# A change to a kernel

A Trainium2 kernel in raw Bass. Each change is traced through the code before it is run; then its result is given, and at the end why.

## The inputs

From the reference program:

~~~python
kernel_name = 'mk_decoder_postln_d2_seqx_r4_80c7e3'
~~~

The reference program's inputs, by name, type and shape:

~~~text
x: float32 [8, 256, 256]
ctx_1024: float32 [8, 120, 256]
L0_attn_kernel: float32 [3, 16, 256, 64]
L0_attn_WO: float32 [1, 1024, 256]
L0_xattn_Wq: float32 [256, 256]
L0_xattn_bq: float32 [256]
L0_xattn_Wk: float32 [256, 256]
L0_xattn_bk: float32 [256]
L0_xattn_Wv: float32 [256, 256]
L0_xattn_bv: float32 [256]
L0_xattn_Wo: float32 [256, 256]
L0_xattn_bo: float32 [256]
L0_ffn_w_gate: float32 [1024, 256]
L0_ffn_w_up: float32 [1024, 256]
L0_ffn_w_down: float32 [256, 1024]
L1_attn_ln1_g: float32 [256]
L1_attn_ln1_b: float32 [256]
L1_attn_ln2_g: float32 [256]
L1_attn_ln2_b: float32 [256]
L1_attn_Wq: float32 [256, 256]
L1_attn_bq: float32 [256]
L1_attn_Wk: float32 [256, 256]
L1_attn_bk: float32 [256]
L1_attn_Wv: float32 [256, 256]
L1_attn_bv: float32 [256]
L1_attn_Wi: float32 [256, 1]
L1_attn_bi: float32 [1]
L1_attn_Wf: float32 [256, 1]
L1_attn_bf: float32 [1]
L1_attn_Wo: float32 [256, 256]
L1_attn_bo: float32 [256]
L1_attn_W1: float32 [256, 768]
L1_attn_b1: float32 [768]
L1_attn_W2: float32 [768, 256]
L1_attn_b2: float32 [256]
L1_xattn_Wq: float32 [256, 256]
L1_xattn_bq: float32 [256]
L1_xattn_Wk1: float32 [256, 256]
L1_xattn_bk1: float32 [256]
L1_xattn_Wk2: float32 [256, 256]
L1_xattn_bk2: float32 [256]
L1_xattn_Wv1: float32 [256, 256]
L1_xattn_bv1: float32 [256]
L1_xattn_Wv2: float32 [256, 256]
L1_xattn_bv2: float32 [256]
L1_xattn_Wo: float32 [256, 256]
L1_xattn_bo: float32 [256]
L1_xattn_g0: float32 [256]
L1_xattn_beta0: float32 [256]
L1_xattn_g1: float32 [256]
L1_xattn_beta1: float32 [256]
L1_ffn_cn_w1: float32 [256, 256]
L1_ffn_cn_b1: float32 [256]
L1_ffn_cn_w2: float32 [256, 128]
L1_ffn_cn_b2: float32 [128]
L1_ffn_cn_w3: float32 [128, 64]
L1_ffn_cn_b3: float32 [64]
L1_ffn_cn_w4: float32 [64, 1]
L1_ffn_cn_b4: float32 [1]
L1_ffn_gc_w1: float32 [256, 128]
L1_ffn_gc_b1: float32 [128]
L1_ffn_gc_w2: float32 [128, 64]
L1_ffn_gc_b2: float32 [64]
L1_ffn_gc_w3: float32 [64, 1]
L1_ffn_gc_b3: float32 [1]
L1_ffn_adaptive_range: float32 [1]
~~~

## The kernel

This version passes the check below. Parts that the changes do not touch are left out, as marked.

~~~python
from contextlib import ExitStack
import concourse.bass as bass
from concourse import mybir
ALU = mybir.AluOpType
ACT = mybir.ActivationFunctionType
AX = mybir.AxisListType
F32 = mybir.dt.float32
BF16 = mybir.dt.bfloat16
P = 128
EPS = 1e-5
MAGIC = 12582912.0
COL_NAMES = ["L0_xattn_bq", "L0_xattn_bk", "L1_attn_ln1_g", "L1_attn_ln1_b", "L1_attn_ln2_g",
             "L1_attn_ln2_b", "L1_attn_b1", "L1_xattn_bq", "L1_xattn_bk1", "L1_xattn_bk2",
             "L1_xattn_g0", "L1_xattn_beta0", "L1_ffn_cn_b1", "L1_ffn_cn_b2", "L1_ffn_gc_b1"]
ROW_NAMES = ["L0_xattn_bv", "L0_xattn_bo", "L1_attn_bv", "L1_attn_bo", "L1_attn_b2",
# ... lines 16 to 18 left out
class Signal:
    def __init__(self, sem, per, before=0, stride=1):
        self.sem, self.per, self.before, self.stride = sem, per, before, stride
    def at(self, it, k):
        return it * self.per + self.before + self.stride * (k - 1) + 1
# ... lines 24 to 32 stand in the diff
    NB = 2
    NI = B // NB
    T = NB * S // P
    TS = S // P
# ... lines 37 to 43 stand in the diff
    G3 = I["L1_ffn_cn_w3"].shape[1]
    CYCLES = 3
    STEPS = (((0, 0),), ((1, 0), (0, 1)), ((1, 1), (0, 2)), ((1, 2),))
    NC = NB * M
    W0 = 1.0 / (DH0 * DH0 * H)
    with ExitStack() as es:
        def sb(name, shape, dt=F32):
            return es.enter_context(nc.sbuf_tensor(name, shape, dt))
        def signal(name, per=1):
            return Signal(es.enter_context(nc.semaphore(name)), per)
        def signals(name, steps, each=1):
            sem = es.enter_context(nc.semaphore(name))
            return {n: Signal(sem, each * len(steps), each * i) for i, n in enumerate(steps)}
# ... lines 57 to 59 left out
        PS = es.enter_context(nc.psum_tensor("PS", [P, 8, 512], F32))
        def bank(n):
            return PS[:, n, :]
        def bank16(n):
            return PS[:, n, :].bitcast(BF16)
# ... lines 65 to 67 left out
        SCORE_1 = (3, 4, 5, 6)
        MLP_OUT = (2, 1)
# ... lines 70 to 76 stand in the diff
        ident16 = sb("ident16", [P, P], BF16)
        upto = sb("upto", [P, S])
# ... lines 79 to 88 left out
        def view(room, first, parts, shape, dt=F32):
            n = 1
            for d in shape:
                n *= d
            words = n if dt == F32 else n // 2
            flat = room[0:parts, first:first + words]
            flat = flat if dt == F32 else flat.bitcast(dt)
            names = ["abcde"[i] for i in range(len(shape))]
            return flat.rearrange("p (%s) -> p %s" % (" ".join(names), " ".join(names)),
                                  **dict(zip(names[1:], shape[1:])))
# ... lines 99 to 102 left out
        xw_names = ["Wq", "Wk", "Wv", "Wo"]
        x0w = {n: sb("x0T" + n, [P, KD, D]) for n in xw_names}
        wg16 = sb("wg16", [P, KD, F0], BF16)
        wu16 = sb("wu16", [P, KD, F0], BF16)
        wd16 = sb("wd16", [P, C0, D], BF16)
        late = sb("late", [P, 8192])
# ... lines 109 to 120 left out
        cols = sb("cols", [P, I["cols"].shape[1]])
# ... lines 122 to 128 left out
        rows = sb("rows", [P, len(ROW_NAMES), D])
# ... lines 130 to 135 left out
        reach7 = sb("reach7", [P, 1])
        w_mean = sb("w_mean", [P, 3])
# ... lines 138 to 144 stand in the diff
        xs["m"] = xs["z0"] = xs["z1"] = xs["1"]
        xs["4"] = xs["2"]
        xs["3"], xs["h"], xs["5"] = (view(r, 0, P, [T, D]) for r in (x3_room, xh_room, x5_room))
# ... lines 148 to 154 stand in the diff
        v0 = view(work, V, P, [T, H * DH0])
        q0 = view(work, Q, P, [J, N])
        k0 = view(work, K, P, [J, NB, S])
        e0 = view(work, E, P, [2, TS, 2, S])
        e0t = view(work, E + 2048, P, [2, 2, TS, S])
# ... lines 160 to 163 left out
        ctxt = sb("ctxt", [P, KD, NC])
# ... lines 165 to 170 left out
        ex = view(work, K + 1024, P, [2, HC, M])
        maxx = sb("maxx", [P, 2, HC])
        ext = view(work, K + 2944, M, [2, HC, S])
# ... lines 174 to 181 left out
        minus_magic = sb("minus_magic", [P, 1])
# ... lines 183 to 242 left out
        gsum = sb("gsum", [P, KD, NB])
        gh1 = sb("gh1", [P, NB])
# ... lines 245 to 255 stand in the diff
        filled = signal("filled")
# ... lines 257 to 275 stand in the diff
        TAIL = {"z0": (10, 2), "z1": (11, 3), "5": (13, 2)}
        EARLY = {"1": (0, 1), "2": (2, 1), "3": (4, 1), "m": (6, 1), "4": (8, 1)}
# ... lines 278 to 284 left out
        q0_done, q0_kept = signal("q0_done", J), signal("q0_kept", J)
        k0_done, k0_kept = signal("k0_done", J), signal("k0_kept", J)
# ... lines 287 to 297 stand in the diff
        v1_done, v1_kept = signal("v1_done", 2), signal("v1_kept", 2)
        UX = NB * KD * TS
        qx_done, qx_kept = signal("qx_done", NB), signal("qx_kept", NB)
        sx_done, mx_done, dx_done, px_done = (signal(n, UX) for n in ("sx_done", "mx_done", "dx_done", "px_done"))
        tx_done, tx_kept = signal("tx_done", UX), signal("tx_kept", UX)
# ... lines 303 to 328 left out
        GX = NB * KD
# ... lines 330 to 332 left out
        o1_kept = signal("o1_kept", GX)
# ... lines 334 to 349 left out
        coef_kept, coef_crossed, coef_ready, x5_scaled = signal_rounds("coef_steps", ("kept", "crossed", "ready", "x5 scaled"), NB)
# ... lines 351 to 354 left out
        N_CONST = 13
        N_ZEROED = 1
# ... lines 357 to 384 stand in the diff
                                 I["L0_attn_kernel"][n, :, k * P:(k + 1) * P, :].rearrange("h p d -> p h d")
                                 ).then_inc(got["v0" if n == 2 else "qk0"].sem, 16)
            load_ctx(sp, 0)
            load_x(sp, 0)
            wo = I["L0_attn_WO"][0].rearrange("(d j e) m -> e d j m", j=J, e=2)
# ... lines 390 to 401 stand in the diff
                sp.dma_start(m_w[n][:, :, :], by_tile(I["L1_attn_" + n], KD)).then_inc(got["attn1"].sem, 16)
            sp.dma_start(w1[:, :, :], by_tile(I["L1_attn_W1"], KD)).then_inc(got["attn1"].sem, 16)
            sp.dma_start(w2[:, :, :], by_tile(I["L1_attn_W2"], C1)).then_inc(got["attn1"].sem, 16)
            for e, n in enumerate(("Wf", "Wi")):
                for k in range(KD):
                    sp.dma_start(wfi[:, k, e:e + 1], I["L1_attn_" + n][k * P:(k + 1) * P, :]).then_inc(got["attn1"].sem, 16)
            for n in ("Wq", "Wo"):
                sp.dma_start(c_w[n][:, :, :], by_tile(I["L1_xattn_" + n], KD)).then_inc(got["x1"].sem, 16)
            for t, n, k in ((n_w1, "cn_w1", KD), (n_w2, "cn_w2", KD), (g_w1, "gc_w1", KD)):
                sp.dma_start(t[:, :, :], by_tile(I["L1_ffn_" + n], k)).then_inc(got["ffn1"].sem, 16)
# ... lines 412 to 422 stand in the diff
        @blk.tensor
        def _(pe):
            def turn(it, name, src, b):
                for c in range(KD):
                    for ts in range(TS):
                        mm = pe.transpose(bank(TURN_BANK[name][b])[:, c * S + ts * P:c * S + (ts + 1) * P],
                                          src[:, TS * b + ts, c * P:(c + 1) * P], ident[:, :])
                mm.then_inc(turned[name].sem, 1)
            def turn_normed(it, name, src, b):
                pe.wait_ge(normed[{"x1": "1", "x4": "4"}.get(name, name)].sem, normed[{"x1": "1", "x4": "4"}.get(name, name)].at(it, b + 1))
# ... lines 433 to 446 left out
            def project_rows(it, lhs, weight, kc, width, t, n):
                for k in range(kc):
# ... lines 449 to 488 stand in the diff
                    mm = pe.matmul(bank(VALUE_FILL[n]), turned_x[:, k, t * P:(t + 1) * P],
                                   wv0[:, k, h * 512:(h + 1) * 512], start=(k == 0), stop=(k == KD - 1))
# ... lines 491 to 500 left out
            def keys0(it, j):
                if j == 0:
                    pe.wait_ge(q0_kept.sem, q0_kept.at(it, J))
                elif j == 4:
                    pe.wait_ge(p1_done.sem, p1_done.at(it - 1, GX * HC))
# ... lines 506 to 509 left out
                else:
                    pe.wait_ge(k0_kept.sem, k0_kept.at(it, min(j, 4)))
                for k in range(KD):
                    mm = pe.matmul(bank(KEY_FILL[j]), wk0[:, k, j * P:(j + 1) * P], turned_x[:, k, :],
                                   start=(k == 0), stop=(k == KD - 1))
                mm.then_inc(k0_done.sem, 1)
            def project_first():
# ... lines 517 to 523 stand in the diff
                    for k in range(KD):
                        mm = pe.matmul(bank(7 - n % 2), turned_x[:, k, t * P:(t + 1) * P],
                                       wv0[:, k, h * 512:(h + 1) * 512], start=(k == 0), stop=(k == KD - 1))
                    mm.then_inc(v0_done.sem, 1)
                pe.wait_ge(got["qk0"].sem, 16 * 2 * KD)
                for j in range(J):
                    if j < 2:
                        pe.wait_ge(v0_kept.sem, 2 * T - 1 + j)
                    else:
                        pe.wait_ge(q0_kept.sem, j - 1)
                    for k in range(KD):
                        mm = pe.matmul(bank(7 - j % 2), wq0[:, k, j * P:(j + 1) * P], turned_x[:, k, :],
                                       start=(k == 0), stop=(k == KD - 1))
                    mm.then_inc(q0_done.sem, 1)
                for j in range(J):
                    if j < 2:
                        pe.wait_ge(q0_kept.sem, J - 1 + j)
                    else:
                        pe.wait_ge(k0_kept.sem, j - 1)
                    for k in range(KD):
                        mm = pe.matmul(bank(7 - j % 2), wk0[:, k, j * P:(j + 1) * P], turned_x[:, k, :],
                                       start=(k == 0), stop=(k == KD - 1))
                    mm.then_inc(k0_done.sem, 1)
            def scores0(it, u, last=None):
                j, b = u // NB, u % NB
                if u == 0:
                    pe.wait_ge(q0_kept.sem, q0_kept.at(it, J))
                    pe.wait_ge(k0_kept.sem, k0_kept.at(it, J - 2))
# ... lines 552 to 556 left out
                if u == NB * (J - 2):
                    pe.wait_ge(k0_kept.sem, k0_kept.at(it, J))
                for st in range(TS):
                    for hh in range(2):
                        rows = slice(hh * DH0, (hh + 1) * DH0)
                        mm = pe.matmul(bank(2 * (u % 2) + hh)[:, st * S:(st + 1) * S],
                                       q0[rows, j, b * S + st * P:b * S + (st + 1) * P],
                                       k0[rows, j, b, :], start=True, stop=True)
                        if st == TS - 1:
                            mm.then_inc(s0_done.sem, 1)
            def turn0(it, u):
# ... lines 568 to 582 stand in the diff
                    pe.wait_ge(summed["out"].sem, summed["out"].at(last, NB))
                pe.wait_ge(t0_kept_v.sem, t0_kept_v.at(it, u + 1))
                pe.wait_ge(t0_kept_a.sem, t0_kept_a.at(it, u + 1))
# ... lines 586 to 596 left out
            def out0(it, t, lo, hi):
                if t == 0 and lo == 0:
                    if first_pass(it):
                        pe.wait_ge(got["o0"].sem, 16 * 2)
                    pe.wait_ge(p0_done.sem, p0_done.at(it, 2 * (U0 - 1)))
                if t == 0:
                    pe.wait_ge(o0_kept.sem, o0_kept.at(it, hi))
                for j in range(lo, hi):
                    mm = pe.matmul(bank(t // 2)[:, (t % 2) * D:(t % 2 + 1) * D], o0t[:, j, t * P:(t + 1) * P], wo0[:, j, :],
# ... lines 606 to 621 stand in the diff
                        mm = pe.matmul(bank(n)[:, c * NC:(c + 1) * NC], weight[:, k, c * P:(c + 1) * P], src[k],
                                       start=(k == 0), stop=(k == KD - 1))
                mm.then_inc(done.sem, 1)
            def context_token_major(n, weight, src, done):
                for b in range(NB):
                    for k in range(KD):
                        mm = pe.matmul(bank(n)[0:M, b * D:(b + 1) * D], src[k][:, b * M:(b + 1) * M], weight[:, k, :],
# ... lines 629 to 635 stand in the diff
                context_token_major(7, x0w["Wv"], [ctxt[:, k, :] for k in range(KD)], vx_done)
            def context1(it, kv):
                if first_pass(it) and kv == 0:
                    pe.wait_ge(got["ctx"].sem, 16 * 4)
# ... lines 640 to 648 left out
            def queries_x(it, b):
                pe.wait_ge(kept["x1"].sem, kept["x1"].at(it, b + 1))
                project_columns(x0w["Wq"], b, 4 + b, turned_a).then_inc(qx_done.sem, 1)
            def scores_x(it, n):
                b, c, st = n // 4, n // 2 % 2, n % 2
# ... lines 654 to 658 left out
                for g in range(2):
                    rows = slice(64 * g, 64 * (g + 1))
                    mm = pe.matmul(bank(SCORE_X[n % 2] + g)[:, 0:4 * M], qx[rows, c, b * S + st * P:b * S + (st + 1) * P],
                                   kxm[rows, n // 2 % 2, :, :], start=True, stop=True)
                mm.then_inc(sx_done.sem, 1)
            def turn_x(it, n):
                pe.wait_ge(px_done.sem, px_done.at(it, n + 1))
                if n > 0:
                    pe.wait_ge(tx_kept.sem, tx_kept.at(it, n))
# ... lines 668 to 674 stand in the diff
                pe.wait_ge(tx_kept.sem, tx_kept.at(it, 2 * m + 2))
                if m == 0:
                    pe.wait_ge(vx_kept.sem, vx_kept.at(it, 1))
# ... lines 678 to 688 left out
            def out_x(it, b):
                pe.wait_ge(ox_kept.sem, ox_kept.at(it, KD * (b + 1)))
                pe.wait_ge(dx_done.sem, dx_done.at(it, UX - 1))
                project_batch(it, oxt, x0w["Wo"], KD, b, TOKEN_X[b]).then_inc(yx_done.sem, 1)
# ... lines 693 to 699 left out
            def gate(it, t):
# ... lines 701 to 708 left out
            def up(it, t):
# ... lines 710 to 723 left out
            def down(it, t):
# ... lines 725 to 741 left out
                pe.wait_ge(got["x1"].sem, 16 * 2)
# ... lines 743 to 782 left out
            def mlp1(it, u):
                b, c0 = u // (C1 // 2), 2 * (u % (C1 // 2))
# ... lines 785 to 800 left out
                pe.wait_ge(kept["x4"].sem, kept["x4"].at(it, b + 1))
                project_columns(c_w["Wq"], b, QUERY_1[b], turned_a).then_inc(q1_done.sem, 1)
            def scores_1(it, n):
# ... lines 804 to 810 left out
                for kv in range(2):
                    for r in (n % HP, n % HP + 1):
                        rows = slice(32 * r, 32 * (r + 1))
# ... lines 814 to 839 left out
                pe.wait_ge(kept["c0"].sem, kept["c0"].at(it, b + 1))
# ... lines 841 to 862 left out
            def global_net_1(it, b, then):
                pe.wait_ge(kept["c0"].sem, kept["c0"].at(it, b + 1))
                if then is not None:
                    pe.wait_ge(k0_kept.sem, k0_kept.at(then, 5))
# ... lines 867 to 899 left out
            def turn_final(it, b, then=None):
# ... lines 901 to 903 left out
                if b == 0 and then is not None:
                    pe.wait_ge(k0_kept.sem, k0_kept.at(then, J - 2))
# ... lines 906 to 919 stand in the diff
                        keys0(it, J - 2)
                    if u + 1 < U0:
                        scores0(it, u + 1, last)
                    if last is not None and u == 0:
                        keys0(it, J - 1)
# ... lines 925 to 927 left out
                    if u in (U0 - 1, U0 + 1):
# ... lines 929 to 939 stand in the diff
                            pe.wait_ge(w_scaled.sem, 1)
# ... lines 941 to 951 stand in the diff
                turn_normed(it, "x1", xs["1"], 0)
# ... lines 953 to 974 left out
                if then is not None:
# ... lines 976 to 982 stand in the diff
                context1(it, 0)
                gate(it, 1)
# ... lines 985 to 987 left out
                up(it, 1)
# ... lines 989 to 1059 left out
            def one_pass(it, last=None, then=None):
# ... lines 1061 to 1063 left out
                if first_pass(it):
                    fold_norms()
                    pe.wait_ge(folded.sem, len(FOLDED))
                    pe.wait_ge(got["ffn1"].sem, 16 * 7)
                    pe.wait_ge(small_ready.sem, N_SMALL)
# ... lines 1069 to 1079 stand in the diff
                one_pass(it, last=it - 1, then=it + 1)
            one_pass(NI - 1, last=NI - 2)
            turn_final(NI - 1, 1)
        @blk.scalar
        def _(act):
            def keep(it, name, b, scale=None, bias=None):
                n = TURN_BANK[name][b]
                act.wait_ge(turned[name].sem, turned[name].at(it, b + 1))
# ... lines 1088 to 1093 left out
                op.then_inc(kept[name].sem, 1)
            def keep_queries(it, b, n, dst, bias, done, signal_kept):
                act.wait_ge(done.sem, done.at(it, b + 1))
                for c in range(KD):
# ... lines 1098 to 1114 stand in the diff
            def keep_q0(it, j):
                act.wait_ge(q0_done.sem, q0_done.at(it, j + 1))
                act.mul(q0[:, j, :], bank(7), W0).then_inc(q0_kept.sem, 1)
            def keep_k0(it, j):
                act.wait_ge(k0_done.sem, k0_done.at(it, j + 1))
                act.copy(k0[:, j, :, :].rearrange("p b s -> p (b s)"), bank(KEY_FILL[j])).then_inc(k0_kept.sem, 1)
            def keep_first():
                for n in range(2 * T):
                    act.wait_ge(v0_done.sem, n + 1)
                    act.copy(v0[:, n // 2, n % 2 * 512:(n % 2 + 1) * 512], bank(7 - n % 2)).then_inc(v0_kept.sem, 1)
# ... lines 1125 to 1127 left out
                for j in range(J):
                    act.wait_ge(k0_done.sem, j + 1)
                    act.copy(k0[:, j, :, :].rearrange("p b s -> p (b s)"), bank(7 - j % 2)).then_inc(k0_kept.sem, 1)
            def exp0(it, u):
# ... lines 1132 to 1145 stand in the diff
            def load_table(function):
                act.activation(table_probe[:, 0:1], minus_magic[:, 0:1], function, scale=0.0)
            def attn0(it, last=None):
                load_table(ACT.Exp)
                for u in range(U0 + 2):
                    if u < U0:
                        exp0(it, u)
                    if last is not None and u < 2:
                        keep_k0(it, J - 2 + u)
                    if u >= 2 and u % 2 == 1:
# ... lines 1156 to 1168 stand in the diff
                    act.activation(ex[:, n % 2, :, :], ex[:, n % 2, :, :], ACT.Exp).then_inc(px_done.sem, 1)
                keep(it, "x1", 0)
# ... lines 1171 to 1178 left out
                for n in range(UX):
                    if n + 1 < UX:
                        exp_x(n + 1)
                    m = n // 2
# ... lines 1183 to 1190 stand in the diff
                if then is not None:
                    keep_v0(then, 6)
                    keep_v0(then, 7)
            def ffn0(it, then=None):
# ... lines 1195 to 1199 left out
                def keep_hidden(t):
                    act.wait_ge(hq_turned.sem, hq_turned.at(it, t + 1))
                    act.copy(hqt[:, t % 2, :, :].rearrange("p c s -> p (c s)"), bank16(2)).then_inc(hq_kept.sem, 1)
# ... lines 1203 to 1246 left out
            def attn1(it, then=None):
# ... lines 1248 to 1269 left out
                def square(u):
                    b, c0 = u // (C1 // 2), 2 * (u % (C1 // 2))
# ... lines 1272 to 1274 left out
                for u in range(C1):
                    c0 = 2 * (u % (C1 // 2))
# ... lines 1277 to 1319 left out
            def coupled_ffn(it, then=None):
                def keep_c0(b):
                    n = TURN_BANK["c0"][b]
                    act.wait_ge(turned["c0"].sem, turned["c0"].at(it, b + 1))
# ... lines 1324 to 1326 left out
                    op.then_inc(kept["c0"].sem, 1)
                def gelu_1(r, b):
# ... lines 1329 to 1332 left out
                    for c in range(KD):
                        src = bank(HIDDEN[b])[:, c * S:(c + 1) * S] if r == 0 else z_now[:, b, c, :]
# ... lines 1335 to 1378 left out
            act.dma_start(cols[:, :], I["cols"]).then_inc(got["cols"].sem, 16)
            act.dma_start(n_b3[:, :], I["L1_ffn_cn_b3"].rearrange("(p c) -> p c", c=1)).then_inc(got["cols"].sem, 16)
            act.dma_start(g_b2[:, :], I["L1_ffn_gc_b2"].rearrange("(p c) -> p c", c=1)).then_inc(got["cols"].sem, 16)
            act.dma_start(rows[:, :, :], I["rows"].partition_broadcast(P)).then_inc(got["rows"].sem, 16)
            act.dma_start(scalars[:, :], I["scalars"].partition_broadcast(P)).then_inc(got["rows"].sem, 16)
            def one_pass(it, last=None, then=None):
# ... lines 1385 to 1387 left out
                if first_pass(it):
                    act.wait_ge(small_ready.sem, N_SMALL)
                attn1(it, then)
                cross1(it, then)
                coupled_ffn(it, then)
            act.wait_ge(got["cols"].sem, 16 * N_COLS)
            keep_first()
            one_pass(0, then=1)
            for it in range(1, NI - 1):
                one_pass(it, last=it - 1, then=it + 1)
            one_pass(NI - 1, last=NI - 2)
        @blk.vector
        def _(dve):
            def norm_stats(it, name, src, b):
                for t in range(TS * b, TS * b + TS):
                    op = dve.bn_stats(stat[:, t, :], src(t))
# ... lines 1404 to 1434 left out
            def sum_weight(i, n):
                if i == 0:
                    dve.wait_ge(got["ffn0"].sem, 16 * 3)
                dve.tensor_reduce(w_sum[:, i:i + 1], wn[n][:, :, :], AX.XY, ALU.add, apply_absolute_value=True
                                  ).then_inc(w_summed.sem, 1)
            def scale_weights():
                dve.wait_ge(w_totalled.sem, 1)
                dve.tensor_scalar(w_mean[:, :], bank(7)[:, 0:3], 1.0 / (F0 * D), 1e-5, ALU.mult, ALU.max).then_inc(w_scaled.sem, 1)
                dve.wait_ge(w_scaled.sem, 1)
                dve.reciprocal(w_scale[:, :], w_mean[:, :]).then_inc(w_scaled.sem, 1)
            def round_weight(i, n, step):
                flat = wn[n][:, :, :].rearrange("p a b -> p (a b)")
                if step == 0:
                    dve.wait_ge(w_scaled.sem, 2)
                    dve.tensor_scalar(flat, flat, w_scale[:, i:i + 1], MAGIC, ALU.mult, ALU.add).then_inc(w_rounding.sem, 1)
                elif step == 1:
                    dve.wait_ge(w_rounding.sem, 2 * i + 1)
# ... lines 1452 to 1462 stand in the diff
                    dve.tensor_reduce(nmax0[:, u % 2, hh, :], bank(2 * (u % 2) + hh).rearrange("p (t s) -> p t s", t=TS), AX.X, ALU.max,
                                      negate=True).then_inc(m0_done.sem, 1)
            def inverse0(it, u):
                dve.wait_ge(p0_done.sem, p0_done.at(it, 2 * (u + 1)))
                if u > 1:
# ... lines 1468 to 1475 stand in the diff
                    op = dve.tensor_tensor(v1[:, kv, b, :], bank(MLP_OUT[kv])[0:M, b * D:(b + 1) * D],
                                           row["L1_xattn_bv%d" % (kv + 1)][0:M, :], ALU.add)
                op.then_inc(v1_kept.sem, 1)
            def attn0(it, last=None, then=None):
                for u in range(U0 + 2):
                    if u + 1 < U0:
# ... lines 1482 to 1513 left out
                    if u == 8:
                        dve.wait_ge(vx_done.sem, vx_done.at(it, 1))
                        for b in range(NB):
                            op = dve.tensor_tensor(vxp[:, b, :, ::2, :],
# ... lines 1518 to 1525 stand in the diff
                    dve.wait_ge(y0_done.sem, y0_done.at(it, b + 1))
                    dve.tensor_tensor(pair(res, b), halfbank(0, b), pair(xa, b), ALU.add).then_inc(summed["1"].sem, 1)
# ... lines 1528 to 1853 left out
            def sum_out(it, b):
# ... lines 1855 to 1873 left out
                                                  in1=res[:, t, :], op0=ALU.mult, op1=ALU.add)
# ... lines 1875 to 1882 stand in the diff
            dve.wait_ge(got["rows"].sem, 16 * N_ROWS)
            for dst, src, f in ((half_b4, b4, 0.5), (half_gb3, gb3, 0.5), (reach3, reach, 0.3), (reach7, reach, 0.7)):
                dve.tensor_scalar(dst[:, :], src[:, :], f, None, ALU.mult).then_inc(small_ready.sem, 1)
# ... lines 1886 to 1903 left out
        def _(pool):
# ... lines 1905 to 1913 left out
            def fold_gains():
                pool.wait_ge(turned["x1"].sem, turned["x1"].at(0, NB))
# ... lines 1916 to 1987 left out
                pool.wait_ge(turned["x4"].sem, turned["x4"].at(it, NB))
# ... lines 1989 to 2028 left out
            pool.affine_select(out=upto[:, :], in_=upto[:, :], compare_op=ALU.is_ge, fill=0.0, base=0,
                               pattern=[[1, S]], channel_multiplier=-1).then_inc(const_ready.sem, 1)
            pool.affine_select(out=causal[:, :, :], in_=causal[:, :, :], compare_op=ALU.is_ge, fill=-1e9, base=0,
                               pattern=[[-P, TS], [1, S]], channel_multiplier=-1).then_inc(const_ready.sem, 1)
# ... lines 2033 to 2036 left out
            for m in (head_mask, head_mask16):
                pool.affine_select(out=m[:, :], in_=m[:, :], compare_op=ALU.is_ge, fill=0.0, base=DH - 1,
                                   pattern=[[DH, HC]], channel_multiplier=-1).then_inc(const_ready.sem, 1)
            pool.wait_ge(const_ready.sem, N_CONST - 3)
            for q, m in ((quarter_mask, head_mask), (quarter_mask16, head_mask16)):
                pool.tensor_tensor(q[:, :], m[:, 0:HC // 2], m[:, HC // 2:HC], ALU.add).then_inc(const_ready.sem, 1)
            pool.wait_ge(const_ready.sem, N_CONST - 1)
            pool.tensor_tensor(parity_mask16[:, :], quarter_mask16[:, 0:2], quarter_mask16[:, 2:4], ALU.add
                               ).then_inc(const_ready.sem, 1)
            pool.wait_ge(const_ready.sem, N_CONST)
# ... lines 2047 to 2052 left out
_INS = ["x", "ctx_1024", "L0_attn_kernel", "L0_attn_WO",
# ... lines 2054 to 2064 left out
def kernel(**inputs):
# ... lines 2066 to 2070 left out
    arrays, args = {}, {}
    host = {n: _np.asarray(inputs[n]) for n in _INS}
# ... lines 2073 to 2079 stand in the diff
    shape = inputs["x"].shape
    out = nc.dram_tensor("out_0_dram", shape, _mybir.dt.float32, kind="ExternalOutput").ap()
# ... lines 2082 to 2084 left out
~~~

## The check

Each version is built for the chip and then run in the instruction-level simulator with its race detector on. The run must end, and the outputs must be finite and agree with the reference within bounds. A version can fail by a data race, a semaphore race, a deadlock, NaN or inf, wrong values, a read of memory that it has not written, or a refusal by the build. The simulator fills memory that was never written with NaN and refuses most reads of bytes that still belong to an earlier tile.

## Change 1, to the kernel above

~~~diff
--- before.py
+++ after.py
@@ -24,9 +24,9 @@
 def first_pass(it):
     return isinstance(it, int) and it == 0
 def decoder(nc, I, out):
-    x, ctx_in = I["x"], I["ctx_1024"]
+    x = I["x"]
     B, S, D = x.shape
-    M = ctx_in.shape[1]
+    M = I["ctxT"].shape[2]
     H, DH0 = I["L0_attn_kernel"].shape[1], I["L0_attn_kernel"].shape[3]
     DH = D // H
     KD = D // P
@@ -37,7 +37,7 @@
     N = NB * S
     J = H * DH0 // P
     HC = P // DH
-    F0 = I["L0_ffn_w_gate"].shape[0]
+    F0 = I["L0_ffn_w_gate"].shape[1]
     F1 = I["L1_attn_W1"].shape[1]
     C0, C1 = F0 // P, F1 // P
     G2 = I["L1_ffn_cn_w2"].shape[1]
@@ -70,7 +70,7 @@
         QUERY_1 = (2, 0)
         BACK, OUT_1 = (0, 3), (1, 4)
         HIDDEN, TWISTED = (2, 6), (1, 0)
-        TURN_BANK = {"xa": (7, 7), "x1": (0, 1), "h": (0, 1), "m": (0, 1), "x4": (0, 1), "c0": (1, 0)}
+        TURN_BANK = {"x1": (0, 1), "h": (0, 1), "m": (0, 1), "x4": (0, 1), "c0": (1, 0)}
         VALUE_FILL = (7, 6, 7, 7, 7, 7, 7, 7)
         KEY_FILL = (7, 7, 7, 7, 5, 7, 5, 7)
         ident = sb("ident", [P, P])
@@ -138,7 +138,6 @@
         w_scale = sb("w_scale", [P, 3])
         w_sum = sb("w_sum", [P, 3])
         xa = sb("xa", [P, T, D])
-        ctx = sb("ctx", [M, NB, D])
         x3_room, xh_room, x5_room = sb("x3_room", [P, T * D]), sb("xh_room", [P, T * D]), sb("x5_room", [P, T * D])
         x1_room, x2_room = sb("x1_room", [P, T * D]), sb("x2_room", [P, T * D])
         xs = {"1": view(x1_room, 0, P, [T, D]), "2": view(x2_room, 0, P, [T, D])}
@@ -148,7 +147,6 @@
         y = xs["5"]
         res = sb("res", [P, T, D])
         turned_a = sb("turned_a", [P, KD, N])
-        x_t = view(x3_room, 0, P, [T, D])
         turned_x = sb("turned_x", [P, KD, N])
         V, Q, K, E, R = 0, 4096, 8192, 12288, 16384
         work = sb("work", [P, R + 2240])
@@ -245,11 +243,9 @@
         gh2w = view(work, R, G3, [NB, P])
         gth = sb("gth", [P, NB])
         base = sb("base", [P, NB])
-        x0n = {n: view(late, 6144 + 512 * i, P, [KD, D]) for i, n in enumerate(xw_names)}
-        wn = {"gate": view(late, 0, P, [C0, D]), "up": view(late, 2048, P, [C0, D]), "down": view(late, 4096, P, [KD, F0])}
-        wn16 = {n: view(r, 0, P, [2048], BF16) for n, r in zip(("gate", "up", "down"), (x1_room, xh_room, x5_room))}
-        x_in, xt_in = signal("x_in", 16), signal("xt_in", 16)
-        ctx_in_s = signal("ctx_in", 16)
+        wn = {"gate": view(late, 0, P, [KD, F0]), "up": view(late, 2048, P, [KD, F0]), "down": view(late, 4096, P, [C0, D])}
+        x_in, xt_in = signal("x_in", 16), signal("xt_in", 16 * NB)
+        ctx_in_s = signal("ctx_in", 16 * NB)
         got = {n: signal("got_" + n) for n in ("v0", "qk0", "o0", "x0", "ffn0", "ctx", "attn1", "x1", "ffn1",
                                                "cols", "rows")}
         out_sent = signal("out_sent", 16)
@@ -257,19 +253,14 @@
         const_ready = signal("const_ready")
         zeroed = signal("zeroed")
         small_ready = signal("small_ready")
-        prep_turned = signal("prep_turned")
-        prep_kept = signal("prep_kept")
         w_summed = signal("w_summed")
         w_totalled = signal("w_totalled")
         w_scaled = signal("w_scaled")
         w_rounding = signal("w_rounding")
         w_rounded = signal("w_rounded")
-        prep16_turned = signal("prep16_turned")
-        prep16_kept = signal("prep16_kept")
         signs_done = signal("signs_done")
         TURNS = ("x1", "h", "m", "x4", "c0")
         turned, kept = signals("turned", TURNS, NB), signals("turn_kept", TURNS, NB)
-        turned["xa"], kept["xa"] = signal("xa_turned", NB), signal("xa_kept", NB)
         def signals_at(name, steps, each, places):
             sem = es.enter_context(nc.semaphore(name))
             return {n: Signal(sem, each, *places[n]) for n in steps}
@@ -287,11 +278,10 @@
         U0 = J * NB
         s0_done, m0_done, p0_done = signal("s0_done", U0 * 2), signal("m0_done", U0 * 2), signal("p0_done", U0 * 2)
         i0_done, n0_done = signal("i0_done", U0), signal("n0_done", U0)
-        t0_done = signal("t0_done", 2 * U0)
+        t0_done = signal("t0_done", U0)
         t0_kept_v, t0_kept_a = signal("t0_kept_dve", U0), signal("t0_kept_act", U0)
         av0_done, o0_kept = signal("av0_done", U0), signal("o0_kept", J)
         y0_done = signal("y0_done", TS)
-        ctx_turned, ctx_kept = signal("ctx_turned"), signal("ctx_kept")
         kx_done, kx_kept, kxm_done = signal("kx_done"), signal("kx_kept"), signal("kxm_done", NB * KD)
         vx_done, vx_kept = signal("vx_done"), signal("vx_kept")
         k1_done, k1_kept, k1m_done = signal("k1_done", 2), signal("k1_kept", 2), signal("k1m_done", NB * KD)
@@ -357,28 +347,32 @@
         N_SMALL = 10
         N_COLS, N_ROWS = 3, 2
         blk = es.enter_context(nc.Block())
+        def half_of(tile, g):
+            return tile.rearrange("p h t (s e i) -> p (h t s) e i", e=2, i=64)[:, :, g, :]
         def by_tile(w, k):
             return w.rearrange("(k p) n -> p k n", k=k)
         def load_x(sp, it):
             if not first_pass(it):
                 sp.wait_ge(normed["1"].sem, normed["1"].at(it - 1, NB))
             sp.dma_start(xa[:, :, :], x[it * NB:(it + 1) * NB].rearrange("b (t p) d -> p (b t) d", p=P)).then_inc(x_in.sem, 16)
-        def load_x_to_turn(sp, it):
+        def load_turned_x(sp, it):
             if not first_pass(it):
-                sp.wait_ge(turned["xa"].sem, turned["xa"].at(it - 1, NB))
-            if not (isinstance(it, int) and it < 2):
-                sp.wait_ge(o1_kept.sem, o1_kept.at(it - 2, GX))
-            sp.dma_start(x_t[:, :, :], x[it * NB:(it + 1) * NB].rearrange("b (t p) d -> p (b t) d", p=P)).then_inc(xt_in.sem, 16)
+                sp.wait_ge(k0_done.sem, k0_done.at(it - 1, J))
+            for b in range(NB):
+                sp.dma_start(turned_x[:, :, b * S:(b + 1) * S], I["xT"][it * NB + b].rearrange("(k p) s -> p k s", p=P)
+                             ).then_inc(xt_in.sem, 16)
         def load_ctx(sp, it):
             if not first_pass(it):
-                sp.wait_ge(ctx_turned.sem, ctx_turned.per * it)
-            sp.dma_start(ctx[:, :, :], ctx_in[it * NB:(it + 1) * NB].rearrange("b m d -> m b d")).then_inc(ctx_in_s.sem, 16)
+                sp.wait_ge(k1_done.sem, k1_done.at(it - 1, 2))
+            for b in range(NB):
+                sp.dma_start(ctxt[:, :, b * M:(b + 1) * M], I["ctxT"][it * NB + b].rearrange("(k p) m -> p k m", p=P)
+                             ).then_inc(ctx_in_s.sem, 16)
         def store(sp, it):
             sp.wait_ge(normed["out"].sem, normed["out"].at(it, NB))
             sp.dma_start(out[it * NB:(it + 1) * NB].rearrange("b (t p) d -> p (b t) d", p=P), y[:, :, :]).then_inc(out_sent.sem, 16)
         @blk.sync
         def _(sp):
-            load_x_to_turn(sp, 0)
+            load_turned_x(sp, 0)
             for n, w in ((2, wv0), (0, wq0), (1, wk0)):
                 for k in range(KD):
                     sp.dma_start(w[:, k, :].rearrange("p (h d) -> p h d", h=H),
@@ -390,12 +384,11 @@
             for e in range(2):
                 sp.dma_start(wo0[e * DH0:(e + 1) * DH0, :, :], wo[e]).then_inc(got["o0"].sem, 16)
             for n in xw_names:
-                sp.dma_start(x0n[n][:, :, :], by_tile(I["L0_xattn_" + n], KD)).then_inc(got["x0"].sem, 16)
-            for n, k in (("gate", C0), ("up", C0), ("down", KD)):
+                sp.dma_start(x0w[n][:, :, :], by_tile(I["L0_xattn_" + n], KD)).then_inc(got["x0"].sem, 16)
+            for n, k in (("gate", KD), ("up", KD), ("down", C0)):
                 sp.dma_start(wn[n][:, :, :], by_tile(I["L0_ffn_w_" + n], k)).then_inc(got["ffn0"].sem, 16)
-            load_x_to_turn(sp, 1)
-            load_ctx(sp, 1)
-            sp.wait_ge(prep16_kept.sem, 6)
+            load_turned_x(sp, 1)
+            sp.wait_ge(w_rounded.sem, 3)
             for n in ("Wk1", "Wk2", "Wv1", "Wv2"):
                 sp.dma_start(c_w[n][:, :, :], by_tile(I["L1_xattn_" + n], KD)).then_inc(got["ctx"].sem, 16)
             for n in ("Wv", "Wo"):
@@ -412,11 +405,12 @@
             for t, n in ((n_w3, "cn_w3"), (n_w4, "cn_w4"), (g_w2, "gc_w2"), (g_w3, "gc_w3")):
                 sp.dma_start(t[:, :], I["L1_ffn_" + n]).then_inc(got["ffn1"].sem, 16)
             load_x(sp, 1)
+            load_ctx(sp, 1)
             for it in range(1, NI - 1):
-                load_x_to_turn(sp, it + 1)
+                load_turned_x(sp, it + 1)
                 store(sp, it - 1)
+                load_x(sp, it + 1)
                 load_ctx(sp, it + 1)
-                load_x(sp, it + 1)
             store(sp, NI - 2)
             store(sp, NI - 1)
             sp.wait_ge(out_sent.sem, 16 * NI)
@@ -449,40 +443,14 @@
                     mm = pe.matmul(bank(n)[:, (t % 2) * width:(t % 2 + 1) * width], lhs[:, k, t * P:(t + 1) * P],
                                    weight[:, k, :], start=(k == 0), stop=(k == kc - 1))
                 return mm
-            def turn_cross_weights():
-                pe.wait_ge(got["x0"].sem, 16 * len(xw_names))
-                for i, n in enumerate(xw_names):
-                    if i:
-                        pe.wait_ge(prep_kept.sem, i)
-                    for k in range(KD):
-                        for o in range(KD):
-                            mm = pe.transpose(bank(7)[:, k * D + o * P:k * D + (o + 1) * P],
-                                              x0n[n][:, o, k * P:(k + 1) * P], ident[:, :])
-                    mm.then_inc(prep_turned.sem, 1)
             def total_weights():
                 pe.wait_ge(w_summed.sem, 3)
-                pe.wait_ge(ctx_kept.sem, 1)
                 pe.matmul(bank(7)[:, 0:3], ones[:, :], w_sum[:, :], start=True, stop=True).then_inc(w_totalled.sem, 1)
-            def turn_ffn_weights():
-                for i, n in enumerate(("gate", "up", "down")):
-                    pe.wait_ge(w_rounded.sem, i + 1)
-                    for g in range(2):
-                        u = 2 * i + g
-                        if u >= 1:
-                            pe.wait_ge(prep16_kept.sem, u)
-                        for q in range(8):
-                            if n == "down":
-                                k, o = 4 * g + q // 2, q % 2
-                                src = wn16[n][:, o * F0 + k * P:o * F0 + (k + 1) * P]
-                            else:
-                                k, o = g, q
-                                src = wn16[n][:, o * D + k * P:o * D + (k + 1) * P]
-                            mm = pe.transpose(bank16(7)[:, q * P:(q + 1) * P], src, ident16[:, :])
-                        mm.then_inc(prep16_turned.sem, 1)
             def values0(it, n):
                 t, h = n // 2, n % 2
                 if n == 0:
-                    pe.wait_ge(kept["xa"].sem, kept["xa"].at(it, NB))
+                    pe.wait_ge(xt_in.sem, xt_in.at(it, 16 * NB))
+                    pe.wait_ge(vx_kept.sem, vx_kept.at(it - 1, 1))
                 elif n > 1:
                     pe.wait_ge(v0_kept.sem, v0_kept.at(it, n))
                 for k in range(KD):
@@ -517,7 +485,7 @@
                 pe.wait_ge(got["v0"].sem, 16 * KD)
                 for n in range(2 * T):
                     if n == 0:
-                        pe.wait_ge(kept["xa"].sem, NB)
+                        pe.wait_ge(xt_in.sem, 16 * NB)
                     elif n > 1:
                         pe.wait_ge(v0_kept.sem, n - 1)
                     t, h = n // 2, n % 2
@@ -568,15 +536,17 @@
                 pe.wait_ge(n0_done.sem, n0_done.at(it, u + 1))
                 if u == 0:
                     pe.wait_ge(k0_kept.sem, k0_kept.at(it, J - 1))
+                if u > 0:
+                    pe.wait_ge(t0_kept_v.sem, t0_kept_v.at(it, u))
+                    pe.wait_ge(t0_kept_a.sem, t0_kept_a.at(it, u))
                 for hh in range(2):
-                    read = (t0_kept_v, t0_kept_a)[hh]
-                    if u > 0:
-                        pe.wait_ge(read.sem, read.at(it, u))
                     for tt in range(TS):
                         for st in range(TS):
-                            mm = pe.transpose(bank(4 + hh)[:, tt * S + st * P:tt * S + (st + 1) * P],
-                                              e0[:, u % 2, st, hh, tt * P:(tt + 1) * P], ident[:, :])
-                    mm.then_inc(t0_done.sem, 1)
+                            for g in range(2):
+                                rows, place = slice(64 * g, 64 * (g + 1)), 64 * ((hh * TS + tt) * TS + st)
+                                mm = pe.transpose(bank(4 + g)[:, place:place + 64],
+                                                  e0[rows, u % 2, st, hh, tt * P:(tt + 1) * P], ident[rows, rows])
+                mm.then_inc(t0_done.sem, 1)
             def weigh0(it, u, last):
                 j, b = u // NB, u % NB
                 if u == 0 and last is not None:
@@ -606,16 +576,6 @@
                                    start=(j == 0), stop=(j == J - 1))
                 if t % 2 and hi == J:
                     mm.then_inc(y0_done.sem, 1)
-            def turn_context(it):
-                pe.wait_ge(ctx_in_s.sem, ctx_in_s.at(it, 16))
-                if first_pass(it):
-                    pe.wait_ge(prep_kept.sem, 4)
-                pe.wait_ge(k0_kept.sem, k0_kept.at(it, J))
-                for b in range(NB):
-                    for c in range(KD):
-                        mm = pe.transpose(bank(7)[:, c * NC + b * M:c * NC + (b + 1) * M], ctx[:, b, c * P:(c + 1) * P],
-                                          ident[0:M, 0:M])
-                mm.then_inc(ctx_turned.sem, 1)
             def context_feature_major(n, weight, src, done):
                 for c in range(KD):
                     for k in range(KD):
@@ -629,7 +589,10 @@
                                        start=(k == 0), stop=(k == KD - 1))
                 mm.then_inc(done.sem, 1)
             def context0_keys(it):
-                pe.wait_ge(ctx_kept.sem, ctx_kept.at(it, 1))
+                pe.wait_ge(ctx_in_s.sem, ctx_in_s.at(it, 16 * NB))
+                pe.wait_ge(k0_kept.sem, k0_kept.at(it, J))
+                if first_pass(it):
+                    pe.wait_ge(got["x0"].sem, 16 * len(xw_names))
                 context_feature_major(7, x0w["Wk"], [ctxt[:, k, :] for k in range(KD)], kx_done)
             def context0_values(it):
                 pe.wait_ge(kx_kept.sem, kx_kept.at(it, 1))
@@ -668,7 +631,9 @@
                 else:
                     pe.wait_ge(qx_kept.sem, qx_kept.at(it, NB))
                 for h in range(HC):
-                    mm = pe.transpose(bank(4 + h // 4)[0:M, (h % 4) * P:(h % 4 + 1) * P], ex[:, n % 2, h, :], ident[:, :])
+                    for g in range(2):
+                        rows = slice(64 * g, 64 * (g + 1))
+                        mm = pe.transpose(bank(4 + g)[0:M, h * 64:(h + 1) * 64], ex[rows, n % 2, h, :], ident[rows, rows])
                 mm.then_inc(tx_done.sem, 1)
             def weigh_x(it, m, then=None):
                 b, c = m // KD, m % KD
@@ -906,14 +871,6 @@
                 for ts in range(TS):
                     mm = pe.transpose(bank(n)[:, ts * P:(ts + 1) * P], mixed[:, b, ts * P:(ts + 1) * P], ident[:, :])
                 mm.then_inc(final_turned.sem, 1)
-            def turn_input(it, b):
-                if b == 0:
-                    pe.wait_ge(xt_in.sem, xt_in.at(it, 16))
-                    if not first_pass(it):
-                        pe.wait_ge(vx_kept.sem, vx_kept.at(it - 1, 1))
-                else:
-                    pe.wait_ge(kept["xa"].sem, kept["xa"].at(it, b))
-                turn(it, "xa", x_t, b)
             def attn0(it, last=None, then=None):
                 for u in range(U0 + 2):
                     if last is not None and u == 0:
@@ -929,11 +886,6 @@
                         out0(it, u - (U0 - 1), 0, J - 2)
                     if 1 <= u <= U0:
                         turn0(it, u - 1)
-                    if u == 2:
-                        if first_pass(it):
-                            turn_cross_weights()
-                    if u == 4:
-                        turn_context(it)
                     if u == 6:
                         if first_pass(it):
                             total_weights()
@@ -941,11 +893,6 @@
                         context0_keys(it)
                     if u == 8:
                         context0_values(it)
-                    if then is not None and u in (10, 11):
-                        turn_input(then, u - 10)
-                    if u == 14 and first_pass(it):
-                        pe.wait_ge(kept["xa"].sem, kept["xa"].at(1, NB))
-                        turn_ffn_weights()
                 for t in range(T):
                     out0(it, t, (J - 2, 0)[t % 2], J)
             def cross0(it, then=None):
@@ -976,7 +923,7 @@
                     values0(then, 7)
             def ffn0(it, then=None):
                 if first_pass(it):
-                    pe.wait_ge(prep16_kept.sem, 6)
+                    pe.wait_ge(w_rounded.sem, 3)
                 turn_quantized(it, 0)
                 gate(it, 0)
                 up(it, 0)
@@ -1069,11 +1016,9 @@
                 attn1(it, then)
                 cross1(it, then)
                 coupled_ffn(it, then)
+            project_first()
             pe.wait_ge(const_ready.sem, N_CONST)
             pe.wait_ge(zeroed.sem, N_ZEROED)
-            for b in range(NB):
-                turn_input(0, b)
-            project_first()
             scores0(0, 0)
             one_pass(0, then=1)
             for it in range(1, NI - 1):
@@ -1098,17 +1043,6 @@
                     op = act.activation(dst[:, c, b * S:(b + 1) * S], bank(n)[:, c * S:(c + 1) * S], ACT.Identity,
                                         bias=bias[:, c:c + 1])
                 op.then_inc(signal_kept.sem, 1)
-            def keep_cross_weights():
-                for i, n in enumerate(xw_names):
-                    act.wait_ge(prep_turned.sem, i + 1)
-                    act.copy(x0w[n][:, :, :].rearrange("p k d -> p (k d)"), bank(7)).then_inc(prep_kept.sem, 1)
-            def keep_ffn_weights():
-                for i, (n, w) in enumerate((("gate", wg16), ("up", wu16), ("down", wd16))):
-                    for g in range(2):
-                        u = 2 * i + g
-                        act.wait_ge(prep16_turned.sem, u + 1)
-                        dst = w[:, g, :] if n != "down" else w[:, 4 * g:4 * g + 4, :].rearrange("p k d -> p (k d)")
-                        act.copy(dst, bank16(7)).then_inc(prep16_kept.sem, 1)
             def keep_v0(it, n):
                 act.wait_ge(v0_done.sem, v0_done.at(it, n + 1))
                 act.copy(v0[:, n // 2, n % 2 * 512:(n % 2 + 1) * 512], bank(VALUE_FILL[n])).then_inc(v0_kept.sem, 1)
@@ -1132,14 +1066,14 @@
                 for hh in range(2):
                     act.wait_ge(m0_done.sem, m0_done.at(it, 2 * u + hh + 1))
                     if u > 1:
-                        act.wait_ge(t0_done.sem, t0_done.at(it, 2 * (u - 1)))
+                        act.wait_ge(t0_done.sem, t0_done.at(it, u - 1))
                     for st in range(TS):
                         op = act.activation(e0[:, u % 2, st, hh, :], bank(2 * (u % 2) + hh)[:, st * S:(st + 1) * S], ACT.Exp,
                                             bias=nmax0[:, u % 2, hh, st:st + 1], accum_out=sum0[:, u % 2, hh, st:st + 1])
                     op.then_inc(p0_done.sem, 1)
             def keep_e0t(it, u):
-                act.wait_ge(t0_done.sem, t0_done.at(it, 2 * u + 2))
-                act.copy(e0t[:, u % 2, 1, :, :].rearrange("p a b -> p (a b)"), bank(5)).then_inc(t0_kept_a.sem, 1)
+                act.wait_ge(t0_done.sem, t0_done.at(it, u + 1))
+                act.copy(half_of(e0t[:, u % 2, :, :, :], 1), bank(5).rearrange("p (a i) -> p a i", i=64)).then_inc(t0_kept_a.sem, 1)
             def keep_o0(it, j):
                 act.wait_ge(av0_done.sem, av0_done.at(it, NB * (j + 1)))
                 act.copy(o0t[:, j, :], bank(6)).then_inc(o0_kept.sem, 1)
@@ -1156,13 +1090,6 @@
                         keep_o0(it, (u - 2) // 2)
                     if 1 <= u <= U0:
                         keep_e0t(it, u - 1)
-                    if u == 2 and first_pass(it):
-                        keep_cross_weights()
-                    if u == 4:
-                        act.wait_ge(ctx_turned.sem, ctx_turned.at(it, 1))
-                        act.copy(ctxt[:, :, :].rearrange("p k n -> p (k n)"), bank(7)[:, 0:KD * NC]).then_inc(ctx_kept.sem, 1)
-                    if u == 14 and first_pass(it):
-                        keep_ffn_weights()
             def cross0(it, then=None):
                 def exp_x(n):
                     act.wait_ge(dx_done.sem, dx_done.at(it, n + 1))
@@ -1183,8 +1110,8 @@
                     act.wait_ge(tx_done.sem, tx_done.at(it, n + 1))
                     if m > 1:
                         act.wait_ge(avx_done.sem, avx_done.at(it, m - 1))
-                    act.copy(ext[:, m % 2, :, n % 2 * P:(n % 2 + 1) * P],
-                             PS[0:M, 4:6, :].rearrange("p a (h s) -> p (a h) s", s=P)).then_inc(tx_kept.sem, 1)
+                    act.copy(ext[:, m % 2, :, n % 2 * P:(n % 2 + 1) * P].rearrange("p h (g s) -> p g h s", g=2),
+                             PS[0:M, 4:6, :].rearrange("p g (h s) -> p g h s", s=64)).then_inc(tx_kept.sem, 1)
                     if then is not None and n % 2 == 0:
                         keep_v0(then, 2 + n // 2)
                 load_table(ACT.Silu)
@@ -1452,11 +1379,8 @@
                     dve.tensor_scalar(flat, flat, MAGIC, 1.0, ALU.subtract, ALU.min).then_inc(w_rounding.sem, 1)
                 else:
                     dve.wait_ge(w_rounding.sem, 2 * i + 2)
-                    dve.tensor_scalar(wn16[n][:, :], flat, -1.0, None, ALU.max).then_inc(w_rounded.sem, 1)
-            def keep_input(it, b):
-                dve.wait_ge(turned["xa"].sem, turned["xa"].at(it, b + 1))
-                dve.tensor_copy(turned_x[:, :, b * S:(b + 1) * S], bank(7).rearrange("p (c s) -> p c s", c=KD)
-                                ).then_inc(kept["xa"].sem, 1)
+                    dst = {"gate": wg16, "up": wu16, "down": wd16}[n][:, :, :].rearrange("p a b -> p (a b)")
+                    dve.tensor_scalar(dst, flat, -1.0, None, ALU.max).then_inc(w_rounded.sem, 1)
             def max0(it, u):
                 for hh in range(2):
                     dve.wait_ge(s0_done.sem, s0_done.at(it, 2 * u + hh + 1))
@@ -1468,8 +1392,8 @@
                     dve.wait_ge(n0_done.sem, n0_done.at(it, u - 1))
                 dve.reciprocal(inv0[:, u % 2, :, :], sum0[:, u % 2, :, :]).then_inc(i0_done.sem, 1)
             def keep_e0t(it, u):
-                dve.wait_ge(t0_done.sem, t0_done.at(it, 2 * u + 1))
-                dve.tensor_copy(e0t[:, u % 2, 0, :, :].rearrange("p a b -> p (a b)"), bank(4)).then_inc(t0_kept_v.sem, 1)
+                dve.wait_ge(t0_done.sem, t0_done.at(it, u + 1))
+                dve.tensor_copy(half_of(e0t[:, u % 2, :, :, :], 0), bank(4).rearrange("p (a i) -> p a i", i=64)).then_inc(t0_kept_v.sem, 1)
             def keep_context_values(it, kv):
                 dve.wait_ge(v1_done.sem, v1_done.at(it, kv + 1))
                 for b in range(NB):
@@ -1518,8 +1442,6 @@
                                                    bank(7)[0:M, b * D:(b + 1) * D].rearrange("p (a e d) -> p a e d", e=2, d=DH),
                                                    row["L0_xattn_bv"][0:M, :].rearrange("p (a e d) -> p a e d", e=2, d=DH), ALU.add)
                         op.then_inc(vx_kept.sem, 1)
-                    if then is not None and u in (10, 11):
-                        keep_input(then, u - 10)
             def cross0(it):
                 dve.wait_ge(x_in.sem, x_in.at(it, 16))
                 def sum_1(b):
@@ -1875,8 +1797,6 @@
                 op.then_inc(summed["out"].sem, 1)
             dve.memset(vxp[:, :, :, :, :], 0.0)
             dve.memset(v1p[:, :, :, :, :, :], 0.0).then_inc(zeroed.sem, 1)
-            for b in range(NB):
-                keep_input(0, b)
             dve.wait_ge(zeroed.sem, 1)
             dve.wait_ge(const_ready.sem, N_CONST)
             dve.wait_ge(got["cols"].sem, 16 * N_COLS)
@@ -2073,7 +1993,10 @@
     host["cols"] = _np.concatenate([host[n].reshape(-1, P).T for n in COL_NAMES], axis=1)
     host["rows"] = _np.stack([host[n] for n in ROW_NAMES])
     host["scalars"] = _np.concatenate([host[n] for n in SCALAR_NAMES])
-    for name in _INS + ["cols", "rows", "scalars"]:
+    host["xT"], host["ctxT"] = host["x"].transpose(0, 2, 1), host["ctx_1024"].transpose(0, 2, 1)
+    for n in ("L0_xattn_Wq", "L0_xattn_Wk", "L0_xattn_Wv", "L0_xattn_Wo", "L0_ffn_w_gate", "L0_ffn_w_up", "L0_ffn_w_down"):
+        host[n] = host[n].T
+    for name in [n for n in _INS if n != "ctx_1024"] + ["cols", "rows", "scalars", "xT", "ctxT"]:
         a = _np.ascontiguousarray(host[name])
         arrays[f"in_{name}_dram"] = a
         args[name] = nc.dram_tensor(f"in_{name}_dram", a.shape, _mybir.dt.from_np(a.dtype), kind="ExternalInput").ap()
~~~

### Trace

1. The hunks, in order.
- Shapes: `M` from `ctxT`, `F0` from `w_gate.shape[1]`.
- `TURN_BANK` loses "xa"; `ctx`, `x_t`, `x0n`, `wn16` go; `wn` gets new shapes in `late`.
- `xt_in` and `ctx_in` now count 32 per pass; prep, xa and ctx_turned/ctx_kept semaphores go; `t0_done` is `U0` per pass.
- SP: DMAs go straight into `turned_x`, `ctxt` and `x0w`; order changed; it waits on `w_rounded` 3.
- PE: weight, context and input transposes removed; `values0`, `project_first`, `context0_keys`, `total_weights` waits changed; `turn0` and `turn_x` transpose 64-row halves into banks 4 and 5; start order changed.
- ACT: keep_cross/ffn_weights and the context copy removed; `exp0`, `keep_e0t`, `ext` copy changed.
- DVE: `round_weight` writes `wg16`/`wu16`/`wd16`; `keep_input` removed; `keep_e0t` changed.
- Host: xT, ctxT and seven `.T` weights.

2. Shapes. `v0` rows hold `H * DH0` = 1024 (two 512 halves), so J = 8 and U0 = 16; the code's `KD * D` filling a bank gives KD = 2, D = 256; N = NB·S = 512 gives S = 256, TS = 2. w_gate.T is [D, F0], so `shape[1]` is F0 = 1024. `wn["gate"]` is [P,2,1024] = 2048 words, "down" [P,8,256] = 2048 words, ending at 6144 of 8192. These fit.

3. Are the weights in the old layout? The old `x0w[p,k,o*P+j]` was W[o*P+j, k*P+p], which is W.T[k*P+p, o*P+j]; `by_tile(W.T, KD)` gives exactly that. Gate: the old `wg16[:, g, :]` at q*P+j was w[q*P+j, g*P+p], equal to w.T tiled by KD. Down: w.T is [F0, D] in C0 tiles, matching `wd16 [P, C0, D]`. Absolute sums and rounding are elementwise, so layout does not matter there. Equal values result.

4. Weight ordering. `x0w` first read is `context0_keys`, which on pass 0 waits `got["x0"]` 64; four DMAs of 16 give 64. Later PE readers follow it in program order. `wg16`: `then_inc(w_rounded.sem, 1)` three times, PE waits 3 in `ffn0`. SP waits 3 before writing `c_w` into `late`: the third increment completes the last read of `wn["down"]`, and DVE executes in FIFO order. Closed. No other `late` user in the printed lines touches 6144 onward earlier.

5. `turned_x` RAW. `xt_in.at(it, 32)` = 32·it + 32; two DMAs of 16 per pass. `project_first` waits 32, `values0(1,0)` waits 64. Could pass 1's increments fill pass 0's wait? `load_turned_x(1)` waits `k0_done.at(0, 8)` = 8, which needs matmuls after PE's wait on 32. No. Only full totals are waited on, as the Trainium skill's DMA page requires.

6. `turned_x` WAR. Its PE readers are values, queries and keys. `keys0` j=0 waits `q0_kept` J, so keys come last, and MATMULs complete in program order by the TensorE page. `k0_done` 8(it) therefore covers all reads before the pass it+1 DMA. Closed.

7. Bank 7 without the removed transposes. Pass 0: keys j=6 used bank 7; `turn0(0)` at u=1 waits `k0_kept` J-1 = 7, so ACT's copy is finished before `total_weights` at u=6. DVE then reads `bank(7)[:, 0:3]`; the retained `pe.wait_ge(w_scaled.sem, 1)` precedes context keys at u=7. Later passes: j=7 uses bank 7; `context0_keys` waits `k0_kept.at(it, J)`. Next, `values0(then, 0)` waits `vx_kept.at(it - 1, 1)`, where it-1 is the current pass, so DVE has evacuated the context values. Closed.

8. `turn0` shapes. Input e0[64 rows, 128], identity [64,64] on the same rows, output [128,64] at place 64·((hh·2+tt)·2+st): 0 first, 7·64 = 448 last, ending at 512. The PSUM page forbids different row tiles writing one bank together: g=0 always goes to bank 4, g=1 to bank 5. The increment rides only on the last transpose; concurrent tiles complete in program order by the TensorE page, so it is sound.

9. Copy mapping. `half_of` turns [P,h=2,t=2,S] into "(h t s) e i"; strides 512, 256, 128 merge to step 128, count 8; e=g selects columns s·128 + g·64 + i. The bank's a index is (hh,tt,st), i is 64. Source row st·128+64g+i lands at that column. Equal to the old content. `weigh0` waits both kept semaphores, so the new split between DVE and ACT is covered.

10. `t0_done` counts. `exp0(u)` waits u-1, meaning `turn0(u-2)` finished, the last reader of slot u%2. `keep_e0t(u)` waits u+1. For u=15: 16 = U0, then the next pass starts at 16. `turn0(u)` waits u on both kept semaphores before writing either bank. DVE reads only bank 4, ACT only bank 5. Cycle? `turn0(u-1)` needs ACT's copy of u-2, which precedes ACT's iteration u, and that needs turn u-2 and earlier exps. None.

11. `turn_x`: h·64 up to 512 with HC = 8; banks 4+g per row tile again. The ACT copy reads [M,g,h,64] and writes column n%2·128 + 64g + s of head h; three free dims. The guards are `tx_kept`, or `qx_kept` NB at n=0, which frees both banks 4 and 5. Closed.

12. `ctxt`. RAW: `ctx_in_s.at(it, 32)` = 32(it+1), two DMAs. WAR: `k1_done.at(it-1, 2)`. Readers are context keys and values of layer 0 and `context1` for kv 0 and 1. Is the kv=1 value matmul before or after the key matmul? If it comes after and also reads `ctxt`, the DMA could overwrite `ctxt` under it. The body, lines 640 to 648, is left out. Printed lines do not decide this; it stays open.

13. SP order. `load_ctx(1)` now stands after `load_x(1)` and waits k1 of pass 0, whose weights `got["ctx"]` were issued earlier. In the loop, `load_turned_x(it+1)` waits keys of pass it (u=0), `store(it-1)` follows, then `load_x(it+1)` waits norm 1 of pass it, then k1 of pass it; each is needed only later (cross0 of it, or pass it+1). No cycle.

14. Start. `project_first` uses no `ident`; `const_ready` and `zeroed` are waited on before `scores0`, ahead of `turn0` and `total_weights`. `x3_room` and the three wn16 rooms lose a writer only. `ctx_1024` is no longer read.

15. Weighing. Layouts, banks and counts close. The riskiest new access is the DMA into `ctxt` for the next pass, closed by `sp.wait_ge(k1_done.sem, k1_done.at(it - 1, 2))` provided keys are the last `ctxt` readers in `context1`, which no printed line contradicts. A data race there is the alternative. The forecast is a pass.

Verdict before the run: it passes the check (chance of passing: 77 in 100).

### Result

The version failed with a data race.

~~~text
RaceCondition: Single-core race (core 0)
READ(minus_magic) without proper synchronization with prior op WRITE(minus_magic) which is Pool instruction #12, but this READ is only synchronized with Pool instructions through #4.
Prior Instruction I-11837 :  PL Memset out=[dt.float32@minus_magic_set:[[1, 128], [1, 1]]] mode=Const constant=3409969152  update:S[const_ready]++1
Current Instruction I-6155 : ACT Activation out=[dt.float32@table_probe_set:[[1, 128], [1, 1]]] in=[dt.float32@minus_magic_set:[[1, 128], [1, 1]], 0, 0, 0] func=ActivationFunctionType.Exp 
~~~

## Trying a fix

The message pairs ACT's one-element Exp activation, which `load_table` issues from `attn0`, with the Pool memset of `minus_magic`. #12 is the memset's place among Pool's instructions; #4 is how far ACT is known to follow Pool. ACT waits on no `const_ready` in the printed lines. Before the change, PE waited for `N_CONST` ahead of `project_first()`, so the `v0_done` counts awaited in `keep_first` carried that order to ACT. Moving `project_first()` above the wait removed it: `keep_first` can finish, and `load_table` run, before the memset. ACT needs its own wait for all 13 constants. Placed after `keep_first()`, it covers every `load_table` and leaves PE's early start intact. DVE already waits on `const_ready`; PE waits before `scores0`, ahead of any `ident` use.

~~~diff
--- before.py
+++ after.py
@@ -1320,4 +1320,5 @@
             act.wait_ge(got["cols"].sem, 16 * N_COLS)
             keep_first()
+            act.wait_ge(const_ready.sem, N_CONST)
             one_pass(0, then=1)
             for it in range(1, NI - 1):
~~~

The memset increments `const_ready`, and the full count of 13 includes it, so every later ACT read of `minus_magic` is ordered. Pool's printed constant code waits only on its own count, so no cycle is expected and no space is added. The main risk is a second fault hidden by the early stop: `ctxt` reloaded after `k1_done` while a value matmul in the left-out `context1` body may still read it. Chance of passing: 72 in 100.

The patched version passed the check.

The pass confirms that ACT's own `const_ready` wait removes the reported race, though the patched version was not run on a chip. It cures the fault and keeps PE's early `project_first()`. ACT's first `load_table` now waits for all 13 constants. Putting PE's `const_ready` wait back above `project_first()` would also do, at the cost of that early start. No second fault showed; the suspected `ctxt` hazard rested on a left-out body.

## Why change 1 failed

An order that one engine gets through another's signals lasts only while the signaller waits first. ACT had no printed wait of its own on Pool ahead of this read, so PE's wait ahead of `turn_input` and `project_first()` had protected this read.

The race is real on a chip, where engines are ordered by semaphores alone. Harm is unclear: the input is multiplied by `scale=0.0`, and no printed line reads `table_probe`.

The trace in hindsight. Step 14 went wrong. It noted that `project_first` uses no `ident` and that the PE waits still precede `scores0`, and so tested the moved waits only for PE's own reads. It assumed that no other engine relied on them. It also says that the rooms of `x_t` and `wn16` lose a writer only; they lose their PE transposes as readers too, which does no harm.

The Pool memset of `minus_magic` stands in left-out lines, but the printed code gave a lead: listing ACT's first read of each constant after `keep_first()` would have reached the table warm-up at the head of `attn0`.

Step 12 left a possible second fault, the DMA into `ctxt`, open. The patched version has the same `load_ctx` and `k1_done` wait, and the check, race detector included, reported nothing there; the body of `context1` that would show why is left out. The counts in steps 5 and 10 hold on recounting. In step 6 the count that the DMA for pass `it+1` awaits is `k0_done.at(it, J)`, which is 8(it+1), not 8(it); the order it argues holds. Step 7 places the context keys at `u=7`, but `context0_keys(it)` stands in the `u == 6` branch, after the wait on `w_scaled`, so the order it needs is there. Step 3 wrongly calls the absolute sums elementwise: each is a reduction, and the new layout regroups its terms, so the total is the same only up to floating-point rounding. The reported fault does not come from that.

To carry over. When a wait moves past work that signals another engine, follow those signals: check what the other engine reads next, including dummy reads such as a table warm-up, and whether some chain of waits, its own or through another engine, still orders it after the producer.
